# A change to a kernel

A Trainium2 kernel in raw Bass. Each change is traced through the code before it is run; then its result is given, and at the end why.

## The inputs

The reference program's inputs, by name, type and shape:

~~~text
x: float32 [2, 2048, 640]
ctx_2048: float32 [2, 77, 1024]
fside_Bx4x4_0: float32 [2, 4, 4]
L0_xattn_w_q: float32 [640, 640]
L0_xattn_w_k: float32 [1024, 640]
L0_xattn_w_v: float32 [1024, 640]
L0_xattn_w_k_ip: float32 [1024, 640]
L0_xattn_w_v_ip: float32 [1024, 640]
L0_xattn_w_out: float32 [640, 640]
L0_xattn_b_out: float32 [640]
~~~

## The kernel

This version passes the check below.

~~~python
from contextlib import ExitStack
import concourse.bass as bass
from concourse import mybir
F32 = mybir.dt.float32
F32R = mybir.dt.float32r
ALU = mybir.AluOpType
ACT = mybir.ActivationFunctionType
AX_X = mybir.AxisListType.X
P = 128
BATCH, SEQ, D, C = 2, 2048, 640, 1024
HEADS, DH = 20, 32
DUMMY, IP = 4, 4
TOKENS = 77
TEXT = TOKENS - DUMMY - IP
IMG = DUMMY + IP
IMG_PAD = 32
CTX_COLS = 2 * TEXT + IMG_PAD
BOXES = 4
GRID_W, GRID_H = 64, 32
NEG = -10000.0
SCALE = float(DH) ** -0.5
KD = D // P
KC = C // P
HG = P // DH
GW = HG * TOKENS
HP = 2
PW = GW // HP
PR = P // HP
W = 512
QT = W // P
TILES = SEQ // W
UNITS = BATCH * TILES * KD
PER_TURN = BATCH * KD
AHEAD_Q, AHEAD_S = 2, 1
LATE = KD - 2
BEHIND_OUT = KD
def xattn_kernel(nc, x, ctx, bbox, grid, eye, w_q, w_k, w_v, w_k_ip, w_v_ip, w_out, b_out, out):
    es = ExitStack()
    at = {}
    top = [-(-nc.sbuf_base // 32) * 32]
    def sb(name, shape, dt=F32):
        at[name] = top[0]
        n = 4
        for s in shape[1:]:
            n *= s
        top[0] += -(-n // 32) * 32
        assert top[0] <= nc.sbuf_usable_end, (name, top[0], nc.sbuf_usable_end)
        return nc.alloc_sbuf_tensor_at(name, shape, dt, offset=at[name])
    def over(name, owner, shape, offset=0):
        return nc.alloc_sbuf_tensor_at(name, shape, F32, offset=at[owner] + offset)
    def sem(name):
        return es.enter_context(nc.semaphore(name))
    with es:
        stage = sb("stage", [P, KD, D])
        x_hi = sb("x_hi", [P, BATCH, KD, W], F32R)
        x_lo = sb("x_lo", [P, BATCH, KD, W], F32R)
        wq_hi = sb("wq_hi", [P, KD, D], F32R)
        wq_lo = sb("wq_lo", [P, KD, D], F32R)
        wo_hi = sb("wo_hi", [P, KD, D], F32R)
        wo_lo = sb("wo_lo", [P, KD, D], F32R)
        k_hi = sb("k_hi", [P, BATCH, KD, PW], F32R)
        k_lo = sb("k_lo", [P, BATCH, KD, PW], F32R)
        v = sb("v", [P, BATCH, D])
        q_hi = sb("q_hi", [P, 2, W], F32R)
        q_lo = sb("q_lo", [P, 2, W], F32R)
        prob = sb("prob", [P, 2, HP, QT * PW])
        prob_t = sb("prob_t", [P, HG, W])
        o_hi = sb("o_hi", [P, BATCH, KD, W], F32R)
        o_lo = sb("o_lo", [P, BATCH, KD, W], F32R)
        eye_sb = sb("eye_sb", [P, P + BATCH * IMG])
        ident = eye_sb[:, 0:P]
        fold = eye_sb[:, P:P + BATCH * IMG]
        mask = sb("mask", [P, BATCH, TILES, QT, IMG])
        bias = sb("bias", [P, KD])
        box = sb("box", [P, BATCH, BOXES, 4])
        grid_sb = sb("grid_sb", [P, 1 + TILES * QT])
        text_max = sb("text_max", [P, 2, HP, QT * HP])
        img_max = sb("img_max", [P, 2, QT * HG])
        den = sb("den", [P, 2, 2, QT * HG])
        rden = sb("rden", [P, 2, 2, QT * HG])
        res = sb("res", [P, 2, W])
        half, second = [P, KC // 2, D], KD * W * 4
        wk_raw = over("wk_raw0", "x_hi", half, second), over("wk_raw1", "x_lo", half, second)
        wki_raw = over("wki_raw0", "wo_hi", half), over("wki_raw1", "wo_lo", half)
        wv_raw = over("wv_raw0", "o_hi", half, second), over("wv_raw1", "o_lo", half, second)
        wvi_raw = over("wvi_raw0", "o_hi", half), over("wvi_raw1", "o_lo", half)
        ctx_sb = over("ctx_sb", "res", [P, KC, CTX_COLS])
        img_part = over("img_part", "res", [P, D], KC * CTX_COLS * 4)
        assert at["res"] + (KC * CTX_COLS + D) * 4 <= nc.sbuf_usable_end
        vt = over("vt", "o_hi", [P, BATCH, TOKENS], (KD - 1) * W * 4)
        ps = es.enter_context(nc.psum_tensor("ps", [P, 8, 512], F32))
        Q_BANK, OUT_BANK, T_BANK, O_BANK = 4, 5, 6, 7
        SIDE = 256
        K_PLACES = [(g, 0) for g in range(QT)] + [(O_BANK, SIDE)]
        V_PLACES = [(OUT_BANK, 0)] * KD
        def projected(places, g):
            bank, col = places[g]
            return ps[:, bank, col:col + BATCH * TOKENS].rearrange("p (b n) -> p b n", b=BATCH)
        stage_loaded = [sem(f"stage_loaded{k}") for k in range(KD)]
        stage_hi = sem("stage_hi")
        stage_lo = sem("stage_lo")
        small_loaded = sem("small_loaded")
        ctx_loaded = sem("ctx_loaded")
        raw_loaded = {n: [sem(f"{n}_loaded{h}") for h in range(2)] for n in ("wk", "wki", "wv", "wvi")}
        zeroed = sem("zeroed")
        part_made = sem("part_made")
        part_copied = sem("part_copied")
        mask_step = sem("mask_step")
        kt_made = sem("kt_made")
        k_hi_done = sem("k_hi_done")
        k_lo_done = sem("k_lo_done")
        vt_made = sem("vt_made")
        vt_copied = sem("vt_copied")
        v_made = sem("v_made")
        v_copied = sem("v_copied")
        q_made = sem("q_made")
        q_hi_done = sem("q_hi_done")
        q_lo_done = sem("q_lo_done")
        scores_made = sem("scores_made")
        scores_used = sem("scores_used")
        text_max_done = sem("text_max_done")
        img_max_done = sem("img_max_done")
        shifted = sem("shifted")
        exp_done = sem("exp_done")
        sums_done = sem("sums_done")
        rden_done = sem("rden_done")
        prob_done = sem("prob_done")
        t_made = sem("t_made")
        t_copied = sem("t_copied")
        o_made = sem("o_made")
        o_hi_done = sem("o_hi_done")
        o_lo_done = sem("o_lo_done")
        out_made = sem("out_made")
        res_loaded = [sem(f"res_loaded{k}") for k in range(2)]
        late_loaded = [sem(f"late_loaded{k}") for k in range(LATE)]
        finished = sem("finished")
        stored = [sem(f"stored{k}") for k in range(2)]
        def num(i, c, each=1, plus=0):
            return i * (each * PER_TURN) + (each * c + plus)
        def place(i, c):
            return (c // KD) % BATCH, i + c // PER_TURN, c % KD
        def turns(eng, prologue, step, epilogue):
            prologue()
            for c in range(KD):
                step(0, c)
            with eng.Fori(0, (UNITS - PER_TURN) // PER_TURN) as i:
                for c in range(KD, KD + PER_TURN):
                    step(i, c)
            for c in range(UNITS - KD, UNITS):
                step(0, c)
            epilogue()
        def exists(i, c):
            return not isinstance(i, int) or 0 <= c < UNITS
        def is_early(i, c):
            return isinstance(i, int) and c < KD
        def is_late(i, c):
            return isinstance(i, int) and c >= UNITS - LATE
        def out_tile(i, c):
            if is_late(i, c):
                k = c - (UNITS - LATE)
                return stage[:, k, 0:W], late_loaded[k], 16
            return res[:, c % 2, :], res_loaded[c % 2], i * (16 * PER_TURN // 2) + 16 * (c // 2 + 1)
        G_WQ, G_X0, G_X1, G_WO = range(4)
        def x_group(c):
            return c // KD + 2 if c // KD >= 2 else G_X0 + c // KD
        def stage_jobs(i, c):
            at = c % KD
            if at < 2:
                return [("x", c - at + KD + k) for k in ((0, 1, 2), (3, 4))[at] if exists(i, c - at + KD)]
            if isinstance(i, int) and c in (2, 3):
                return [("w_out", k) for k in ((0, 1, 2), (3, 4))[c - 2]]
            return []
        def load_raw(eng, name, pair, src, halves=(0, 1)):
            for h in halves:
                eng.dma_start(pair[h][:, :, :],
                              src[4 * h:4 * h + 4].rearrange("k p n -> p k n")).then_inc(raw_loaded[name][h], 16)
        block = es.enter_context(nc.Block())
        @block.sync
        def _(sp):
            def load(group, kt, dst_w, src, turn=0):
                job = group * KD + kt
                if group >= 1:
                    sp.wait_ge(stage_lo, turn + job - KD + 1)
                sp.dma_start(stage[:, kt, 0:dst_w], src).then_inc(stage_loaded[kt], 16)
            def residual(i, c):
                tile, loaded, _ = out_tile(i, c)
                if isinstance(i, int) and c < 2:
                    sp.wait_ge(v_made, KD)
                if (not isinstance(i, int) or c >= 2) and not is_late(i, c):
                    sp.wait_ge(stored[c % 2], i * (16 * PER_TURN // 2) + 16 * (c // 2))
                sp.dma_start(tile, x[num(i, c)]).then_inc(loaded, 16)
            def store(i, c):
                sp.wait_ge(finished, num(i, c, 1, 1))
                sp.dma_start(out[num(i, c)], out_tile(i, c)[0]).then_inc(stored[c % 2], 16)
            def prologue():
                sp.dma_start(ctx_sb[:, :, :], ctx).then_inc(ctx_loaded, 16)
                load_raw(sp, "wk", wk_raw, w_k, halves=(0,))
                for kt in range(KD):
                    load(G_WQ, kt, D, w_q[kt])
                sp.dma_start(box[:, :, :, :], bbox).then_inc(small_loaded, 16)
                sp.dma_start(grid_sb[:, :], grid).then_inc(small_loaded, 16)
                sp.dma_start(bias[:, :], b_out).then_inc(small_loaded, 16)
                sp.dma_start(eye_sb[:, :], eye).then_inc(small_loaded, 16)
                load_raw(sp, "wk", wk_raw, w_k, halves=(1,))
                for kt in range(KD):
                    load(G_X0, kt, W, x[kt])
                load_raw(sp, "wki", wki_raw, w_k_ip)
                load_raw(sp, "wv", wv_raw, w_v)
                load_raw(sp, "wvi", wvi_raw, w_v_ip)
            def step(i, c):
                for what, k in stage_jobs(i, c):
                    if what == "x":
                        load(x_group(k), k % KD, W, x[num(i, k)], turn=i * PER_TURN)
                    else:
                        load(G_WO, k, D, w_out[k])
                if exists(i, c - BEHIND_OUT + 1):
                    residual(i, c - BEHIND_OUT + 1)
                if exists(i, c - BEHIND_OUT):
                    store(i, c - BEHIND_OUT)
            def epilogue():
                for c in range(UNITS - KD + 1, UNITS):
                    residual(0, c)
                for c in range(UNITS - KD, UNITS):
                    store(0, c)
                for k in range(2):
                    sp.wait_ge(stored[k], 16 * (UNITS // 2))
            turns(sp, prologue, step, epilogue)
        @block.gpsimd
        def _(pool):
            def low(group, kt, turn, width, raw_chunk, hi, lo):
                job = group * KD + kt
                pool.wait_ge(stage_hi, turn + job + 1)
                nc.gpsimd.tensor_tensor(lo, raw_chunk, hi.bitcast(F32), ALU.subtract).then_inc(stage_lo, 1)
            def x_low(i, c):
                b, _, kt = place(i, c)
                low(x_group(c), kt, i * PER_TURN, W, stage[:, kt, 0:W], x_hi[:, b, kt, :], x_lo[:, b, kt, :])
            def prologue():
                for kt in range(KD):
                    low(G_WQ, kt, 0, D, stage[:, kt, :], wq_hi[:, kt, :], wq_lo[:, kt, :])
            def step(i, c):
                par = c % 2
                pool.wait_ge(rden_done, num(i, c, 1, 1))
                e = prob[:, par, :, :].rearrange("p h (n k) -> p (h n) k", k=TOKENS)
                nc.gpsimd.tensor_tensor(e[:, :, 0:TEXT], e[:, :, 0:TEXT],
                                        rden[:, par, 0, :].unsqueeze(2).to_broadcast([P, QT * HG, TEXT]), ALU.mult)
                nc.gpsimd.tensor_tensor(e[:, :, TEXT:TOKENS], e[:, :, TEXT:TOKENS],
                                        rden[:, par, 1, :].unsqueeze(2).to_broadcast([P, QT * HG, IMG]),
                                        ALU.mult).then_inc(prob_done, 1)
                for what, k in stage_jobs(i, c - 1) if exists(i, c - 1) else []:
                    if what == "x":
                        x_low(i, k)
                    else:
                        low(G_WO, k, 0, D, stage[:, k, :], wo_hi[:, k, :], wo_lo[:, k, :])
            turns(pool, prologue, step, lambda: None)
        @block.scalar
        def _(act):
            def high(group, kt, turn, i16, raw_chunk, hi):
                act.wait_ge(stage_loaded[kt], i16 + 16 * (group + 1))
                nc.scalar.activation(hi, raw_chunk, ACT.Copy).then_inc(stage_hi, 1)
            def x_high(i, c):
                b, _, kt = place(i, c)
                if not isinstance(i, int) or c >= 2 * KD:
                    act.wait_ge(q_made, num(i, (c // KD - 1) * KD))
                high(x_group(c), kt, i * PER_TURN, i * (16 * BATCH), stage[:, kt, 0:W], x_hi[:, b, kt, :])
            def q_high(i, c):
                act.wait_ge(q_made, num(i, c, 1, 1))
                if not isinstance(i, int) or c >= 2:
                    act.wait_ge(scores_made, num(i, c - 2, 1, 1))
                nc.scalar.activation(q_hi[:, c % 2, :], ps[:, Q_BANK, :], ACT.Copy, scale=SCALE).then_inc(q_hi_done, 1)
            def exp(i, c):
                act.wait_ge(shifted, num(i, c, 1, 1))
                nc.scalar.activation(prob[:, c % 2, :, :], prob[:, c % 2, :, :], ACT.Exp).then_inc(exp_done, 1)
            def prologue():
                for kt in range(KD):
                    high(G_WQ, kt, 0, 0, stage[:, kt, :], wq_hi[:, kt, :])
                for kt in range(KD):
                    x_high(0, kt)
                q_high(0, 0)
                copy_part(0)
                act.wait_ge(zeroed, 1)
                for g in range(KD):
                    act.wait_ge(kt_made, g + 1)
                    for j in range(HG):
                        rows = slice(DH * j, DH * j + DH)
                        last = nc.scalar.activation(k_hi[rows, :, g, TOKENS * (j % HP):TOKENS * (j % HP) + TOKENS],
                                                    projected(K_PLACES, g)[rows], ACT.Copy)
                    last.then_inc(k_hi_done, 1)
                q_high(0, 1)
                exp(0, 0)
            def copy_vt(g):
                act.wait_ge(vt_made, g + 1)
                nc.scalar.activation(vt[:, :, :], projected(V_PLACES, g), ACT.Copy).then_inc(vt_copied, 1)
            def copy_v(g):
                act.wait_ge(v_made, g + 1)
                nc.scalar.activation(v[0:TOKENS, :, P * g:P * g + P],
                                     ps[0:TOKENS, OUT_BANK, SIDE:SIDE + BATCH * P].rearrange("p (b n) -> p b n", b=BATCH),
                                     ACT.Copy).then_inc(v_copied, 1)
            def copy_part(n):
                act.wait_ge(part_made, n + 1)
                nc.scalar.activation(img_part[:, 0:512], ps[:, T_BANK, :], ACT.Copy)
                nc.scalar.activation(img_part[:, 512:D], ps[:, O_BANK, 0:D - 512], ACT.Copy).then_inc(part_copied, 1)
            def step(i, c):
                b, t, g = place(i, c)
                if isinstance(i, int) and c == 0:
                    copy_part(1)
                if is_early(i, c):
                    copy_vt(c)
                if exists(i, c + AHEAD_Q) and not is_early(i, c):
                    q_high(i, c + AHEAD_Q)
                for j in range(HG):
                    act.wait_ge(t_made, num(i, c, HG, j + 1))
                    if j == 0 and (not isinstance(i, int) or c >= 1):
                        act.wait_ge(o_made, num(i, c))
                    nc.scalar.activation(prob_t[0:TOKENS, j, :], ps[0:TOKENS, T_BANK + j % 2, :], ACT.Copy).then_inc(t_copied, 1)
                    if j == 1 and is_early(i, c):
                        copy_v(c)
                    if j == is_early(i, c) and exists(i, c + AHEAD_S):
                        exp(i, c + AHEAD_S)
                    if j == 2 and is_early(i, c):
                        q_high(i, c + AHEAD_Q)
                act.wait_ge(o_made, num(i, c, 1, 1))
                if not isinstance(i, int) or c >= 2 * KD:
                    act.wait_ge(out_made, num(i, (c // KD - 1) * KD))
                nc.scalar.activation(o_hi[:, b, g, :], ps[:, O_BANK, :], ACT.Copy).then_inc(o_hi_done, 1)
                for what, k in stage_jobs(i, c):
                    if what == "x":
                        x_high(i, k)
                    else:
                        high(G_WO, k, 0, 0, stage[:, k, :], wo_hi[:, k, :])
            turns(act, prologue, step, lambda: None)
        @block.vector
        def _(dve):
            def q_low(i, c):
                dve.wait_ge(q_hi_done, num(i, c, 1, 1))
                nc.vector.scalar_tensor_tensor(out=q_lo[:, c % 2, :], in0=ps[:, Q_BANK, :], scalar=SCALE,
                                               in1=q_hi[:, c % 2, :].bitcast(F32), op0=ALU.mult,
                                               op1=ALU.subtract).then_inc(q_lo_done, 1)
            def shift_text(i, c):
                b, t, g = place(i, c)
                par = c % 2
                dve.wait_ge(scores_made, num(i, c, 1, 1))
                if not isinstance(i, int) or c >= 2:
                    dve.wait_ge(t_made, num(i, c - 2, HG, HG))
                for h in range(HP):
                    s = ps[:, HP * h:HP * h + HP, 0:2 * PW].rearrange("p a (n k) -> p a n k", k=TOKENS)
                    e = prob[:, par, h, :].rearrange("p (a n k) -> p a n k", a=2, k=TOKENS)
                    top = text_max[:, par, h, :].rearrange("p (a n) -> p a n", a=2)
                    nc.vector.tensor_reduce(top, s[:, :, :, 0:TEXT], AX_X, ALU.max).then_inc(text_max_done, 1)
                    for a in range(2):
                        s2 = s[:, a, :, TEXT:TOKENS].rearrange("p (q h) k -> p q h k", h=HP)
                        e2 = e[:, a, :, TEXT:TOKENS].rearrange("p (q h) k -> p q h k", h=HP)
                        nc.vector.tensor_tensor(e2, s2, mask[:, b, t, 2 * a:2 * a + 2, :].unsqueeze(2).to_broadcast([P, 2, HP, IMG]),
                                                ALU.add)
                    dve.wait_ge(text_max_done, num(i, c, 2, h + 1))
                    last = nc.vector.tensor_tensor(e[:, :, :, 0:TEXT], s[:, :, :, 0:TEXT],
                                                   top.unsqueeze(3).to_broadcast([P, 2, 2 * HP, TEXT]), ALU.subtract)
                last.then_inc(scores_used, 1)
            def shift_img(i, c):
                par = c % 2
                e = prob[:, par, :, :].rearrange("p h (n k) -> p (h n) k", k=TOKENS)[:, :, TEXT:TOKENS]
                m = img_max[:, par, :]
                dve.wait_ge(scores_used, num(i, c, 1, 1))
                nc.vector.tensor_reduce(m, e, AX_X, ALU.max).then_inc(img_max_done, 1)
                dve.wait_ge(img_max_done, num(i, c, 1, 1))
                nc.vector.tensor_tensor(e, e, m.unsqueeze(2).to_broadcast([P, QT * HG, IMG]),
                                        ALU.subtract).then_inc(shifted, 1)
            def sums(i, c):
                par = c % 2
                e = prob[:, par, :, :].rearrange("p h (n k) -> p (h n) k", k=TOKENS)
                dve.wait_ge(exp_done, num(i, c, 1, 1))
                nc.vector.tensor_reduce(den[:, par, 0, :], e[:, :, 0:TEXT], AX_X, ALU.add)
                nc.vector.tensor_reduce(den[:, par, 1, :], e[:, :, TEXT:TOKENS], AX_X, ALU.add).then_inc(sums_done, 1)
                dve.wait_ge(sums_done, num(i, c, 1, 1))
                if not isinstance(i, int) or c >= 2:
                    dve.wait_ge(prob_done, num(i, c - 2, 1, 1))
                nc.vector.reciprocal(rden[:, par, :, :], den[:, par, :, :]).then_inc(rden_done, 1)
            def finish(i, c, bank=OUT_BANK):
                tile, loaded, n = out_tile(i, c)
                dve.wait_ge(out_made, num(i, c, 1, 1))
                dve.wait_ge(loaded, n)
                nc.vector.scalar_tensor_tensor(out=tile, in0=ps[:, bank, :],
                                               scalar=bias[:, c % KD:c % KD + 1], in1=tile,
                                               op0=ALU.add, op1=ALU.add).then_inc(finished, 1)
            def masks():
                steps = [0]
                def then(ins):
                    steps[0] += 1
                    ins.then_inc(mask_step, 1)
                    dve.wait_ge(mask_step, steps[0])
                blocks = [P, TILES * QT, BOXES]
                gx = grid_sb[:, 0:1].unsqueeze(2).to_broadcast(blocks)
                gy = grid_sb[:, 1:].unsqueeze(2).to_broadcast(blocks)
                inside = prob[:, 0, 0, 0:BATCH * TILES * QT * BOXES].rearrange("p (b t m) -> p b t m", b=BATCH, m=BOXES)
                test = prob[:, 0, 1, 0:BATCH * TILES * QT * BOXES].rearrange("p (b t m) -> p b t m", b=BATCH, m=BOXES)
                any_in = prob[:, 1, 0, 0:BATCH * TILES * QT].rearrange("p (b t) -> p b t", b=BATCH)
                dve.wait_ge(small_loaded, 64)
                for b in range(BATCH):
                    edge = [box[:, b, :, k].unsqueeze(1).to_broadcast(blocks) for k in range(4)]
                    then(nc.vector.tensor_tensor(inside[:, b], gx, edge[0], ALU.is_ge))
                    for coord, side, op in ((gx, 2, ALU.is_le), (gy, 1, ALU.is_ge), (gy, 3, ALU.is_le)):
                        then(nc.vector.tensor_tensor(test[:, b], coord, edge[side], op))
                        then(nc.vector.tensor_tensor(inside[:, b], inside[:, b], test[:, b], ALU.mult))
                    m = mask[:, b, :, :, :].rearrange("p t q k -> p (t q) k")
                    then(nc.vector.tensor_scalar(m[:, :, DUMMY:IMG], inside[:, b], -NEG, NEG, ALU.mult, ALU.add))
                    then(nc.vector.tensor_reduce(any_in[:, b], inside[:, b], AX_X, ALU.max))
                    then(nc.vector.tensor_scalar(m[:, :, 0:DUMMY],
                                                 any_in[:, b].unsqueeze(2).to_broadcast([P, TILES * QT, DUMMY]),
                                                 NEG, None, ALU.mult))
            def prologue():
                nc.vector.memset(k_hi[:, :, :, :].bitcast(F32), 0.0)
                nc.vector.memset(k_lo[:, :, :, :].bitcast(F32), 0.0)
                nc.vector.memset(prob_t[64:P, :, :], 0.0)
                nc.vector.memset(v[:, :, :], 0.0).then_inc(zeroed, 1)
                masks()
                dve.wait_ge(stage_lo, KD)
                for kt in range(KD):
                    dve.wait_ge(stage_hi, KD + kt + 1)
                    nc.vector.tensor_tensor(x_lo[:, 0, kt, :], stage[:, kt, 0:W], x_hi[:, 0, kt, :].bitcast(F32),
                                            ALU.subtract).then_inc(stage_lo, 1)
                q_low(0, 0)
                dve.wait_ge(zeroed, 1)
                for g in range(KD):
                    dve.wait_ge(k_hi_done, g + 1)
                    for j in range(HG):
                        rows = slice(DH * j, DH * j + DH)
                        cols = slice(TOKENS * (j % HP), TOKENS * (j % HP) + TOKENS)
                        last = nc.vector.tensor_tensor(
                            k_lo[rows, :, g, cols], projected(K_PLACES, g)[rows],
                            k_hi[rows, :, g, cols].bitcast(F32), ALU.subtract)
                    last.then_inc(k_lo_done, 1)
                q_low(0, 1)
                shift_text(0, 0)
                shift_img(0, 0)
                sums(0, 0)
            def step(i, c):
                if exists(i, c - 1):
                    o_low(i, c - 1)
                if exists(i, c + AHEAD_S):
                    shift_text(i, c + AHEAD_S)
                    shift_img(i, c + AHEAD_S)
                if exists(i, c + AHEAD_Q):
                    q_low(i, c + AHEAD_Q)
                if exists(i, c + AHEAD_S):
                    sums(i, c + AHEAD_S)
                if exists(i, c - BEHIND_OUT):
                    finish(i, c - BEHIND_OUT)
            def o_low(i, c):
                b, t, g = place(i, c)
                dve.wait_ge(o_hi_done, num(i, c, 1, 1))
                nc.vector.tensor_tensor(o_lo[:, b, g, :], ps[:, O_BANK, :], o_hi[:, b, g, :].bitcast(F32),
                                        ALU.subtract).then_inc(o_lo_done, 1)
            def epilogue():
                o_low(0, UNITS - 1)
                for c in range(UNITS - KD, UNITS):
                    finish(0, c, c - (UNITS - KD))
            turns(dve, prologue, step, epilogue)
        @block.tensor
        def _(pe):
            whole = range(3 * KD)
            def three_pass(bank, w_hi, w_lo, m_hi, m_lo, b, g, part):
                cols = slice(P * g, P * g + P)
                steps = [s for kt in range(KD) for s in ((w_hi, m_hi, kt), (w_hi, m_lo, kt), (w_lo, m_hi, kt))]
                for n in part:
                    w, m, kt = steps[n]
                    last = nc.tensor.matmul(ps[:, bank, :], w[:, kt, cols], m[:, b, kt, :],
                                            start=(n == 0), stop=(n == len(steps) - 1))
                return last
            def make_q(i, c, part):
                b, t, g = place(i, c)
                if part[0] == 0:
                    if not isinstance(i, int) or c >= 1:
                        pe.wait_ge(q_lo_done, num(i, c))
                    if g == 0:
                        pe.wait_ge(stage_lo, (i * PER_TURN) + (x_group(c) + 1) * KD)
                last = three_pass(Q_BANK, wq_hi, wq_lo, x_hi, x_lo, b, g, part)
                if part[-1] == 3 * KD - 1:
                    last.then_inc(q_made, 1)
            def make_scores(i, c):
                b, t, g = place(i, c)
                pe.wait_ge(q_lo_done, num(i, c, 1, 1))
                if not isinstance(i, int) or c >= 1:
                    pe.wait_ge(scores_used, num(i, c - 1, 1, 1))
                for q in range(QT):
                    blk = slice(P * q, P * q + P)
                    for n, (m, k) in enumerate(((q_hi, k_hi), (q_hi, k_lo), (q_lo, k_hi))):
                        for h in range(HP):
                            rows = slice(PR * h, PR * h + PR)
                            last = nc.tensor.matmul(ps[:, HP * h + q // 2, PW * (q % 2):PW * (q % 2) + PW],
                                                    m[rows, c % 2, blk], k[rows, b, g, :], start=(n == 0), stop=(n == 2))
                last.then_inc(scores_made, 1)
            def transpose(i, c, j):
                if j == 0:
                    pe.wait_ge(prob_done, num(i, c, 1, 1))
                    if not isinstance(i, int) or c >= 1:
                        pe.wait_ge(t_copied, num(i, c - 1, HG, HG - 1))
                elif j == 1:
                    if not isinstance(i, int) or c >= 1:
                        pe.wait_ge(o_lo_done, num(i, c))
                else:
                    pe.wait_ge(t_copied, num(i, c, HG, j - 1))
                for q in range(QT):
                    last = nc.tensor.transpose(ps[0:TOKENS, T_BANK + j % 2, P * q:P * q + P],
                                               prob[:, c % 2, j // HP, PW * q + TOKENS * (j % HP):PW * q + TOKENS * (j % HP) + TOKENS], ident)
                last.then_inc(t_made, 1)
            def make_o(i, c):
                b, t, g = place(i, c)
                pe.wait_ge(t_copied, num(i, c, HG, HG))
                for j in range(HG):
                    last = nc.tensor.matmul(ps[DH * j:DH * j + DH, O_BANK, :],
                                            v[:, b, P * g + DH * j:P * g + DH * j + DH], prob_t[:, j, :],
                                            start=True, stop=True)
                last.then_inc(o_made, 1)
            def make_out(i, c, part):
                b, t, g = place(i, c)
                if part[0] == 0:
                    if g == 0:
                        pe.wait_ge(o_lo_done, num(i, c, 1, KD))
                        if c // KD % BATCH == 0:
                            pe.wait_ge(stage_lo, (G_WO + 1) * KD)
                    if not isinstance(i, int) or c >= 1:
                        pe.wait_ge(finished, num(i, c))
                last = three_pass(OUT_BANK, wo_hi, wo_lo, o_hi, o_lo, b, g, part)
                if part[-1] == 3 * KD - 1:
                    last.then_inc(out_made, 1)
            def make_last(kt):
                pe.wait_ge(o_lo_done, UNITS - KD + kt + 1)
                for g in range(KD):
                    last = three_pass(g, wo_hi, wo_lo, o_hi, o_lo, BATCH - 1, g, whole[3 * kt:3 * kt + 3])
                    if kt == KD - 1:
                        last.then_inc(out_made, 1)
            def image_part(n, name, raw):
                for kt in range(KC):
                    if kt % 4 == 0:
                        pe.wait_ge(raw_loaded[name][kt // 4], 16)
                    rows = slice(IMG_PAD * (kt % 4), IMG_PAD * (kt % 4) + IMG_PAD)
                    for bank, cols in ((T_BANK, slice(0, 512)), (O_BANK, slice(512, D))):
                        last = nc.tensor.matmul(ps[rows, bank, 0:cols.stop - cols.start],
                                                ctx_sb[:, kt, BATCH * TEXT:CTX_COLS], raw[kt // 4][:, kt % 4, cols],
                                                start=(kt < 4), stop=(kt >= 4))
                last.then_inc(part_made, 1)
            def project_text(places, name, raw, g, half):
                pe.wait_ge(raw_loaded[name][half], 16)
                for kt in range(KC // 2 * half, KC // 2 * (half + 1)):
                    text = ctx_sb[:, kt, 0:BATCH * TEXT].rearrange("p (b n) -> p b n", b=BATCH)
                    nc.tensor.matmul(projected(places, g)[:, :, 0:TEXT], raw[half][:, kt % 4, P * g:P * g + P],
                                     text, start=(kt == 0), stop=(kt == KC - 1))
            def fold_image(places, g, made):
                nc.tensor.matmul(projected(places, g)[:, :, TEXT:TOKENS], img_part[:, P * g:P * g + P],
                                 fold.rearrange("p (b n) -> p b n", b=BATCH), start=True, stop=True).then_inc(made, 1)
            def prologue():
                pe.wait_ge(ctx_loaded, 16)
                for half in range(2):
                    for g in range(KD):
                        project_text(K_PLACES, "wk", wk_raw, g, half)
                make_q(0, 0, whole)
                image_part(0, "wki", wki_raw)
                make_q(0, 1, whole[0:5])
                pe.wait_ge(part_copied, 1)
                pe.wait_ge(small_loaded, 64)
                for g in range(KD):
                    fold_image(K_PLACES, g, kt_made)
                make_q(0, 1, whole[5:15])
                for half in range(2):
                    project_text(V_PLACES, "wv", wv_raw, 0, half)
                pe.wait_ge(k_lo_done, KD)
                make_scores(0, 0)
            def transpose_v(g):
                pe.wait_ge(vt_copied, g + 1)
                for b in range(BATCH):
                    last = nc.tensor.transpose(ps[0:TOKENS, OUT_BANK, SIDE + P * b:SIDE + P * b + P], vt[:, b, :], ident)
                last.then_inc(v_made, 1)
            def early_step(c):
                make_scores(0, c + AHEAD_S)
                if c > 0:
                    project_text(V_PLACES, "wv", wv_raw, c, 1)
                make_q(0, c + AHEAD_Q, whole[0:5])
                if c > 0:
                    fold_image(V_PLACES, c, vt_made)
                make_q(0, c + AHEAD_Q, whole[5:8])
                if c == 0:
                    image_part(1, "wvi", wvi_raw)
                    make_q(0, c + AHEAD_Q, whole[8:12])
                    pe.wait_ge(part_copied, 2)
                    fold_image(V_PLACES, c, vt_made)
                transpose(0, c, 0)
                transpose(0, c, 1)
                transpose_v(c)
                if c > 0:
                    make_q(0, c + AHEAD_Q, whole[8:12])
                transpose(0, c, 2)
                make_q(0, c + AHEAD_Q, whole[12:15])
                transpose(0, c, 3)
                pe.wait_ge(v_copied, c + 1)
                if c + 1 < KD:
                    project_text(V_PLACES, "wv", wv_raw, c + 1, 0)
                make_o(0, c)
            def step(i, c):
                if is_early(i, c):
                    early_step(c)
                    return
                if exists(i, c + AHEAD_S):
                    make_scores(i, c + AHEAD_S)
                if exists(i, c + AHEAD_Q):
                    make_q(i, c + AHEAD_Q, whole)
                if isinstance(i, int) and c == UNITS - 1:
                    pe.wait_ge(scores_used, UNITS)
                    pe.wait_ge(q_lo_done, UNITS)
                    make_last(0)
                    make_last(1)
                for j in range(HG):
                    transpose(i, c, j)
                    if exists(i, c - BEHIND_OUT):
                        make_out(i, c - BEHIND_OUT, whole[max(4 * j - 1, 0):4 * j + 3])
                make_o(i, c)
            def epilogue():
                for kt in range(2, KD):
                    make_last(kt)
            turns(pe, prologue, step, epilogue)
def kernel(x, ctx_2048, fside_Bx4x4_0, L0_xattn_w_q, L0_xattn_w_k, L0_xattn_w_v, L0_xattn_w_k_ip,
           L0_xattn_w_v_ip, L0_xattn_w_out, L0_xattn_b_out):
    import numpy as np
    import concourse.bacc as bacc
    from concourse.bass_utils import run_bass_kernel_spmd
    xs = np.arange(GRID_W, dtype=np.float32) / np.float32(GRID_W - 1)
    ys = np.arange(GRID_H, dtype=np.float32) / np.float32(GRID_H - 1)
    p = np.arange(P)
    blocks = np.arange(TILES * QT)
    grid = np.concatenate([xs[p % GRID_W][:, None], ys[2 * blocks[None, :] + p[:, None] // GRID_W]], axis=1)
    def chunks(w):
        return np.asarray(w).reshape(-1, P, D)
    tokens = np.asarray(ctx_2048).reshape(BATCH, TOKENS, KC, P).transpose(3, 2, 0, 1)
    text = tokens[:, :, :, 0:TEXT].reshape(P, KC, BATCH * TEXT)
    image = tokens[:, :, :, TEXT:].reshape(P, KC, BATCH * IMG)
    arrays = {
        "x": np.asarray(x).reshape(BATCH, TILES, W, KD, P).transpose(1, 0, 3, 4, 2).reshape(UNITS, P, W),
        "ctx": np.concatenate([text, image, np.zeros((P, KC, IMG_PAD - BATCH * IMG), np.float32)], axis=2),
        "bbox": np.broadcast_to(np.asarray(fside_Bx4x4_0)[None], (P, BATCH, BOXES, 4)),
        "grid": grid,
        "eye": np.concatenate([np.eye(P), (p % IMG_PAD)[:, None] == np.arange(BATCH * IMG)], axis=1).astype(np.float32),
        "w_q": chunks(L0_xattn_w_q), "w_k": chunks(L0_xattn_w_k), "w_v": chunks(L0_xattn_w_v),
        "w_k_ip": chunks(L0_xattn_w_k_ip), "w_v_ip": chunks(L0_xattn_w_v_ip), "w_out": chunks(L0_xattn_w_out),
        "b_out": np.asarray(L0_xattn_b_out).reshape(KD, P).T,
    }
    arrays = {k: np.ascontiguousarray(a) for k, a in arrays.items()}
    nc = bacc.Bacc("TRN2", target_bir_lowering=False, num_devices=1)
    args = {k: nc.dram_tensor(f"in_{k}", a.shape, F32, kind="ExternalInput").ap() for k, a in arrays.items()}
    out = nc.dram_tensor("out_tiles", (UNITS, P, W), F32, kind="ExternalOutput").ap()
    xattn_kernel(nc, **args, out=out)
    r = run_bass_kernel_spmd(nc, [{f"in_{k}": a for k, a in arrays.items()}], core_ids=[0])
    got = np.asarray(r.results[0]["out_tiles"])
    return np.ascontiguousarray(got.reshape(TILES, BATCH, KD, P, W).transpose(1, 0, 4, 2, 3).reshape(BATCH, SEQ, D))
~~~

## The check

Each version is built for the chip and then run in the instruction-level simulator with its race detector on. The run must end, and the outputs must be finite and agree with the reference within bounds. A version can fail by a data race, a semaphore race, a deadlock, NaN or inf, wrong values, a read of memory that it has not written, or a refusal by the build. The simulator fills memory that was never written with NaN and refuses most reads of bytes that still belong to an earlier tile.

## Change 1, to the kernel above

~~~diff
--- before.py
+++ after.py
@@ -141,12 +141,7 @@
             return (c // KD) % BATCH, i + c // PER_TURN, c % KD
         def turns(eng, prologue, step, epilogue):
             prologue()
-            for c in range(KD):
-                step(0, c)
-            with eng.Fori(0, (UNITS - PER_TURN) // PER_TURN) as i:
-                for c in range(KD, KD + PER_TURN):
-                    step(i, c)
-            for c in range(UNITS - KD, UNITS):
+            for c in range(UNITS):
                 step(0, c)
             epilogue()
         def exists(i, c):
@@ -308,13 +303,14 @@
                 if exists(i, c + AHEAD_Q) and not is_early(i, c):
                     q_high(i, c + AHEAD_Q)
                 for j in range(HG):
-                    act.wait_ge(t_made, num(i, c, HG, j + 1))
+                    if j % HP == 0:
+                        act.wait_ge(t_made, num(i, c, HP, j // HP + 1))
                     if j == 0 and (not isinstance(i, int) or c >= 1):
                         act.wait_ge(o_made, num(i, c))
                     nc.scalar.activation(prob_t[0:TOKENS, j, :], ps[0:TOKENS, T_BANK + j % 2, :], ACT.Copy).then_inc(t_copied, 1)
                     if j == 1 and is_early(i, c):
                         copy_v(c)
-                    if j == is_early(i, c) and exists(i, c + AHEAD_S):
+                    if j == 1 and exists(i, c + AHEAD_S):
                         exp(i, c + AHEAD_S)
                     if j == 2 and is_early(i, c):
                         q_high(i, c + AHEAD_Q)
@@ -340,7 +336,7 @@
                 par = c % 2
                 dve.wait_ge(scores_made, num(i, c, 1, 1))
                 if not isinstance(i, int) or c >= 2:
-                    dve.wait_ge(t_made, num(i, c - 2, HG, HG))
+                    dve.wait_ge(t_made, num(i, c - 2, HP, HP))
                 for h in range(HP):
                     s = ps[:, HP * h:HP * h + HP, 0:2 * PW].rearrange("p a (n k) -> p a n k", k=TOKENS)
                     e = prob[:, par, h, :].rearrange("p (a n k) -> p a n k", a=2, k=TOKENS)
@@ -488,19 +484,22 @@
                             last = nc.tensor.matmul(ps[:, HP * h + q // 2, PW * (q % 2):PW * (q % 2) + PW],
                                                     m[rows, c % 2, blk], k[rows, b, g, :], start=(n == 0), stop=(n == 2))
                 last.then_inc(scores_made, 1)
-            def transpose(i, c, j):
-                if j == 0:
+            def transpose_pair(i, c, p):
+                if p == 0:
                     pe.wait_ge(prob_done, num(i, c, 1, 1))
                     if not isinstance(i, int) or c >= 1:
                         pe.wait_ge(t_copied, num(i, c - 1, HG, HG - 1))
-                elif j == 1:
-                    if not isinstance(i, int) or c >= 1:
                         pe.wait_ge(o_lo_done, num(i, c))
                 else:
-                    pe.wait_ge(t_copied, num(i, c, HG, j - 1))
+                    pe.wait_ge(t_copied, num(i, c, HG, HP))
                 for q in range(QT):
-                    last = nc.tensor.transpose(ps[0:TOKENS, T_BANK + j % 2, P * q:P * q + P],
-                                               prob[:, c % 2, j // HP, PW * q + TOKENS * (j % HP):PW * q + TOKENS * (j % HP) + TOKENS], ident)
+                    for turn in range(HP):
+                        for half in range(HP):
+                            j2 = (half + turn) % HP
+                            rows = slice(PR * half, PR * half + PR)
+                            cols = PW * q + TOKENS * j2
+                            last = nc.tensor.transpose(ps[0:TOKENS, T_BANK + j2, P * q + PR * half:P * q + PR * half + PR],
+                                                       prob[rows, c % 2, p, cols:cols + TOKENS], eye_sb[rows, PR * half:PR * half + PR])
                 last.then_inc(t_made, 1)
             def make_o(i, c):
                 b, t, g = place(i, c)
@@ -582,14 +581,12 @@
                     make_q(0, c + AHEAD_Q, whole[8:12])
                     pe.wait_ge(part_copied, 2)
                     fold_image(V_PLACES, c, vt_made)
-                transpose(0, c, 0)
-                transpose(0, c, 1)
+                transpose_pair(0, c, 0)
                 transpose_v(c)
                 if c > 0:
                     make_q(0, c + AHEAD_Q, whole[8:12])
-                transpose(0, c, 2)
                 make_q(0, c + AHEAD_Q, whole[12:15])
-                transpose(0, c, 3)
+                transpose_pair(0, c, 1)
                 pe.wait_ge(v_copied, c + 1)
                 if c + 1 < KD:
                     project_text(V_PLACES, "wv", wv_raw, c + 1, 0)
@@ -607,10 +604,10 @@
                     pe.wait_ge(q_lo_done, UNITS)
                     make_last(0)
                     make_last(1)
-                for j in range(HG):
-                    transpose(i, c, j)
+                for p in range(HP):
+                    transpose_pair(i, c, p)
                     if exists(i, c - BEHIND_OUT):
-                        make_out(i, c - BEHIND_OUT, whole[max(4 * j - 1, 0):4 * j + 3])
+                        make_out(i, c - BEHIND_OUT, whole[8 * p:8 + 7 * p])
                 make_o(i, c)
             def epilogue():
                 for kt in range(2, KD):
~~~

### Trace

1. The diff, hunk by hunk.
- `turns`: the `Fori` goes; every engine runs `for c in range(UNITS): step(0, c)`, c = 0..39.
- ACT `step`: `t_made` is waited on once per two j, with 2 counts a unit; `exp` moves to j == 1 for all units.
- `shift_text`: the `t_made` wait becomes `num(i, c - 2, HP, HP)`.
- PE: `transpose` becomes `transpose_pair`. Each [128, 77] transpose becomes two of [64, 77], into banks 6 and 7, with identity blocks from `eye_sb`.
- `early_step`: pair 0, `transpose_v`, the rest of `make_q`, pair 1.
- `step`: two pairs, with `make_out` slices `whole[8 * p:8 + 7 * p]`.

2. Does unrolling change any index? UNITS = 2·4·5 = 40 and PER_TURN = 10. The loop ran c = 5..14 for i = 0, 1, 2, which is 5..34. `num` gives i·each·10 + each·c + plus, linear in 10i + c. `place(0, 23)` gives batch 4 % 2 = 0, tile 2, kt 3, the same as i = 1, c = 13. `x_group(25)` = 7, so job = 35 + kt, matching the old group 5 (c = 15) plus turn 10. `stage_loaded` wants 16·8 = 128, against 32 + 16·6 = 128 before. These agree.

3. Do the `isinstance(i, int)` tests now fire in the wrong place? `is_early` needs c < 5. The w_out jobs need c in (2, 3), which occurs once. `is_late` needs c ≥ 37, which reaches `residual` and `finish` only through the epilogue (the last in-step residual is 39 − 4 = 35). `residual(0, 1)`, at step 5, now waits `v_made` ≥ 5. Early PE steps 0..4 supply five increments without needing that residual, so the added wait can be met. `exists(0, 40)` is false, so no extra work appears at the end.

4. Do the `t_made` counts match? `transpose_pair` ends with one `last.then_inc(t_made, 1)`, so unit c gives 2c+1 and 2c+2. ACT waits at j = 0 for 2c+1 and at j = 2 for 2c+2. For c = 0 that is 1 and 2; for c = 39, 79 and 80. DVE waits 2(c−2)+2, the second pair of unit c−2, before overwriting `prob[:, c % 2]`. Closed.

5. Are banks 6 and 7 free of other engines at a pair's first write? Pair 0 of c ≥ 1 waits `t_copied` ≥ 4(c−1)+3, so j = 2 has left bank 6. It also waits `o_lo_done` ≥ c. That increment follows `o_hi_done`, then `o_made`, and `make_o` waited for `t_copied` 4c, so bank 7 has been read by both engines. Pair 1 waits `t_copied` ≥ 4c+2, which covers j = 0 and 1. For c = 0, `part_copied` 2 precedes. ACT and DVE do not collide with the pairs.

6. Can the earlier `o_lo_done` wait or the later `exp` deadlock? At step 1 PE issues scores(2) and `whole[0:8]` of make_q(3), then needs `o_lo_done` 1. DVE's step 1 starts with `o_low(0)`, which needs `o_hi_done` 1, from the end of ACT step 0 after `o_made` 1. PE issued that at the end of step 0. ACT's `exp(c + 1)` at j = 1 needs `shifted` c+2; DVE gets scores(c+1) from the start of PE step c and `t_made` 2c from the previous unit. Pair 0 of c needs `prob_done` c+1, which rests on `exp(c)` in ACT step c−1.
   In the early steps `q_high(c + 2)` at j = 2 needs `q_made` c+3; PE finishes `whole[12:15]` before pair 1, and pair 1 needs only `t_copied` 4c+2. `copy_v` at j = 1 needs `transpose_v`, issued before pair 1. No cycle. A mid unit c = 20 has the same order without the early parts.

7. Are the new operands right? half = 1: `prob[64:128, par, p, cols]` is [64, 77], and `eye_sb[64:128, 64:128]` is a 64×64 identity on the same partitions. The output is `ps[0:77, 6 + j2, 128q + 64 : 128q + 128]`. Each bank gets columns 0..511 from q = 0..3 and two halves. ACT's `T_BANK + j % 2` and `prob_t[0:TOKENS, j, :]` match p = j // 2, j2 = j % 2. The values are those of the old transpose. Row starts 0 and 64 are legal tile positions, and `make_scores` already uses `PR`-row operands.

8. Are the `make_out` slices complete? p = 0: `whole[0:8]`; p = 1: `whole[8:15]`. Steps 0 and 14 each occur once, so the opening waits and the `out_made` increment survive.

9. Who else on PE writes the same bank? With q = 0 the issue order is:
- A: turn 0, half 0, rows 0–63, bank 6
- B: turn 0, half 1, rows 64–127, bank 7
- C: turn 1, half 0, rows 0–63, bank 7
- D: turn 1, half 1, rows 64–127, bank 6
- then q = 1: A′, rows 0–63, bank 6.

   The rotation keeps A and B apart and C and D apart. Is B ordered against C? They use different row tiles, partitions 0–76 of bank 7 both times, and differ only in columns (64–127, then 0–63). No semaphore lies between them; the only waits are at the head of the pair. The same holds for D and A′ in bank 6.

10. Does queue order close that? The Trainium skill's PSUM page says different row tiles may not access one bank at the same time, that software must synchronise them, and that such writes of one tiling mode in one bank × quadrant raise the collision error at 4 or more fp32 columns per matmul. Its TensorE page says matmuls start and end in program order, yet those on different row groups overlap, with starts about 4 ns apart. So C, on the row group A frees, can stream while B drains into bank 7. Completion order does not stop overlap. The disjoint columns do not help, since the conflict is per bank and quadrant.

11. Does the rest of the kernel rely on such overlap? `make_scores` writes `HP * h + q // 2`: row half 0 only banks 0–1, half 1 only banks 2–3. Row tiles there never share a bank. `make_o` and `image_part` use all 128 rows. The pairs are the only place where two row tiles share a bank. It occurs in the first pair of unit 0 and in each of the 80 pairs.

12. Weighing. Counts, deadlock, indices and values all close. The one fault left is writes from different row tiles into one bank with no wait between, such as B against C in bank 7 and D against A′ in bank 6. It is met at the first `transpose_pair(0, 0, 0)`. The doubt is whether the race detector separates row tiles within one engine's queue; if it takes PE order as enough, the version passes. The forecast is a PSUM bank conflict reported as a data race.

Verdict before the run: it fails with a data race (chance of passing: 38 in 100).

### Result

The version failed with a data race.

~~~text
PsumBankConflict: PSUM bank conflict (core 0): PE WRITE(ps) and the earlier PE WRITE(ps) both use PSUM bank 7, partitions 0-31, and nothing orders them: the earlier instruction is PE instruction #178 and engine PE is only synchronized with PE instructions through #171. PSUM collision: two Tensor Engine matmuls from different row tiles (stationary operands at SBUF partitions 64 and 0, tiling mode 64x128) write the same PSUM bank quadrant (partitions 0-76 and 0-76) without ordering. The PE array runs different row tiles of one tiling mode concurrently; on trn2 this is NRT error 1004 (PSUM_COLLISION) at 4 or more fp32 columns per matmul and silently wrong sums at 1-2 columns.
Prior Instruction I-2786 :  PE Matmult out=[dt.float32@ps_set+3648:[[4096, 77], [1, 64]]] in=[dt.float32@eye_sb_65_set+9280:[[144, 64], [1, 64]], dt.float32@prob_61_set+157773:[[2464, 64], [1, 77]]] start_tensor_calc=True stop_tensor_calc=True is_transpose=True tile_size=(64, 128) tile_position=(64, 0) 
Current Instruction I-2787 :  PE Matmult out=[dt.float32@ps_set+3584:[[4096, 77], [1, 64]]] in=[dt.float32@eye_sb_65_set:[[144, 64], [1, 64]], dt.float32@prob_61_set+77:[[2464, 64], [1, 77]]] start_tensor_calc=True stop_tensor_calc=True is_transpose=True tile_size=(64, 128) tile_position=(0, 0) 
~~~

## Trying a fix

Steps 9 and 10 found it: the message's #178, ps_set+3648 from row tile (64, 0), is B, and ps_set+3584 from (0, 0) is C, both in bank 7. A repair must give each row half its own bank and make the copies gather from both, which keeps the halved transposes.

~~~diff
--- before.py
+++ after.py
@@ -308,5 +308,8 @@
                     if j == 0 and (not isinstance(i, int) or c >= 1):
                         act.wait_ge(o_made, num(i, c))
-                    nc.scalar.activation(prob_t[0:TOKENS, j, :], ps[0:TOKENS, T_BANK + j % 2, :], ACT.Copy).then_inc(t_copied, 1)
+                    side = PR * QT * (j % HP)
+                    nc.scalar.activation(prob_t[0:TOKENS, j, :].rearrange("p (q h n) -> p q h n", h=HP, n=PR),
+                                         ps[0:TOKENS, T_BANK:T_BANK + HP, side:side + PR * QT].rearrange("p h (q n) -> p q h n", n=PR),
+                                         ACT.Copy).then_inc(t_copied, 1)
                     if j == 1 and is_early(i, c):
                         copy_v(c)
@@ -499,5 +502,6 @@
                             rows = slice(PR * half, PR * half + PR)
                             cols = PW * q + TOKENS * j2
-                            last = nc.tensor.transpose(ps[0:TOKENS, T_BANK + j2, P * q + PR * half:P * q + PR * half + PR],
+                            dst = PR * (QT * j2 + q)
+                            last = nc.tensor.transpose(ps[0:TOKENS, T_BANK + half, dst:dst + PR],
                                                        prob[rows, c % 2, p, cols:cols + TOKENS], eye_sb[rows, PR * half:PR * half + PR])
                 last.then_inc(t_made, 1)
~~~

Rows 0-63 now write only bank 6 and rows 64-127 only bank 7, each filling 2·4·64 = 512 columns. Every copy reads both banks: pair 1 waits for two copies, and pair 0 follows make_o's wait for all four and DVE's o_lo_done. No count moves. The remaining risks are the permuted access pattern with three free dimensions on ScalarE and a later fault that the first conflict hid; both look small. Chance of passing: 87 in 100.

The patched version passed the check.

The pass bears out that giving each row half its own bank removes the conflict; the patched version was not run on a chip. The word "must" before the patch is too strict: the rule also allows two row tiles in one bank quadrant when a wait orders their writes. The patch cures the fault and keeps the halved transposes. It gives up bank 6 being free after the copy of j = 2, since j = 3 now reads it too. Pair 0's `t_copied` wait still ends in `HG - 1`; `make_o`'s wait for all four copies covers it, so `HG` there would only state the need.

## Why change 1 failed

The deciding rule comes from the Trainium skill's PSUM page and the message: different row tiles of one tiling mode must not write one bank quadrant unordered. Before the change each transpose took all 128 rows, so banks 6 and 7 had no second row tile. Both sources give error 1004 at 4 or more fp32 columns. Here there are 64 per transpose, so on a chip that error is to be expected; this was not run on one.

The trace in hindsight. The forecast was right, and steps 9 and 10 decided it. The doubt in step 12, whether the checker separates row tiles within the PE queue, is settled by the message: it does. The message names only bank 7; another pair, D against A′ in bank 6, is likely by the same rule and not shown by the run. The patched version has neither, since each half keeps one bank.

To carry over. Where matmuls or transposes use different row tiles, as after a full-height one is split, list the PSUM bank of each tile in issue order and check that two different row tiles of one tiling mode never write one bank quadrant without a wait or an explicit drain, even on disjoint columns.
